# A change to a kernel

A Trainium2 kernel in raw Bass. Each change is traced through the code before it is run; then its result is given, and at the end why.

## The inputs

The reference program's inputs, by name, type and shape:

~~~text
x: float32 [8, 512, 2048]
ctx_4096: float32 [8, 512, 2048]
mask_Bx1x4096_ff1: float32 [8, 1, 2048]
g_xattn: float32 [1]
g_ffn: float32 [1]
L0_xattn_Wq: float32 [256, 512]
L0_xattn_bq: float32 [256]
L0_xattn_Wk: float32 [256, 512]
L0_xattn_bk: float32 [256]
L0_xattn_Wv: float32 [256, 512]
L0_xattn_bv: float32 [256]
L0_xattn_Wo: float32 [512, 256]
L0_xattn_bo: float32 [512]
L0_ffn_router_weight: float32 [64, 2048]
L0_ffn_router_bias: float32 [64]
L0_ffn_expert_bias: float32 [64, 2048]
~~~

## The kernel

This version passes the check below. Parts that the changes do not touch are left out, as marked.

~~~python
from contextlib import ExitStack
import concourse.bass as bass
from concourse import mybir
F32 = mybir.dt.float32
F32R = mybir.dt.float32r
BF16 = mybir.dt.bfloat16
F16 = mybir.dt.float16
ALU = mybir.AluOpType
ACT = mybir.ActivationFunctionType
AX = mybir.AxisListType
NB, D, S = 8, 512, 2048
DT = D // 128
E = 256
H, DH = 8, 32
W = 128
U = 256
NU = S // U
SB = S // 128
NX = 64
EPS = 1e-5
BIG = 1e9
QSCALE = 1.0 / float(DH) ** 0.5
def bf16_parts(v):
    import numpy as np
    parts, rest = [], np.float32(v)
    for _ in range(3):
        bits = np.array([rest], np.float32).view(np.uint32)
        bits = (bits + 0x7FFF + ((bits >> 16) & 1)) & np.uint32(0xFFFF0000)
        p = bits.view(np.float32)[0]
        parts.append(float(p))
        rest = np.float32(rest - p)
    return parts
SLOTS = dict(
    rows=-11.75, z32=-25.75, z_hi=-17.25, z_lo=-17.5, q=-11, q_ev=-12, k=-9, k_ev=-6.5,
    c_hi=-13.25, c_lo=-10.5, v=-10, v_ev=-6.75, v_gap=-5,
    S=0.5, top=2.75, exp=5.75, e_gap=1.25, tp=7.5, td=12.75, mv=13, PV=20.75, on=21.75,
    gelu=24, mg=5, ot_hi=25.25, ot_lo=29.25, WO=30, WO_gap=1.5, xt=32, x1=35.25, bn2=39.5,
    hT=39.75, hT_gap=0.25, ht_hi=42.25, ht_lo=44.5, R=49.75,
    turn=38.25, move=39.25, t_hi=45.25, t_lo=46.5, t_R=53.0, t_gap=0.25, late=16,
    norm2=25.25, c_base=28.75, L=33.25, LT=36.75, c_top=35.5, c_exp=37.25, c_w=41.25, c_sc=42.75, wT=40.5, wt_hi=41.25, wt_lo=42.5, mix=44.5, m_gap=0.25,
    sx=44.75, sx_gap=1.5, x2=46.5, rl=51.75, rl_gap=1,
    x_1=10.0, x_gap=3.75, bn1=74, bn1_gap=1.25, norm1=96.75,
)
ENDS = {
    ("exp", 1): 0, ("tp", 1): 0, ("td", 1): 0, ("mv", 1): 0, ("PV", 1): -3, ("on", 1): -3,
    ("gelu", 1): -3, ("ot_hi", 1): -3, ("ot_lo", 1): -5, ("WO", 1): -4, ("xt", 1): -4, ("x1", 1): -4,
    ("bn2", 1): -6, ("hT", 1): -6, ("ht_hi", 1): -6, ("ht_lo", 1): -6, ("R", 1): -6,
    ("gelu", 2): 0, ("ot_hi", 2): 0, ("ot_lo", 2): 0, ("WO", 2): 0, ("xt", 2): 0, ("x1", 2): 0,
    ("hT", 2): 0, ("ht_hi", 2): 0, ("ht_lo", 2): 0, ("hT", 3): 0, ("ht_hi", 3): 0, ("ht_lo", 3): 0, ("bn2", 3): 0, ("R", 3): 0,
}
NRW = 3
G_IDENT, G_HALF = 2, 6
V_SUM, V_PICK, V_SEL, V_ONES3, V_BQ = 2, 3, 3 + NRW, 4 + NRW, 5 + NRW
V_KEEP, V_SW = 4, 7
TA = 1
TURNED = 3
def gated_block_kernel(nc, x, ctx, mask, g_x, g_f, wqT, wkT, wvT, woT, bq, bk, bv, bo, wrT, rb, eb, out):
    with ExitStack() as st:
        def sb(name, shape, dt=F32):
            return st.enter_context(nc.sbuf_tensor(name, shape, dt))
        def pb(name):
            return st.enter_context(nc.psum_tensor(name, [128, 512], F32))
        def sem(name):
            return st.enter_context(nc.semaphore("s_" + name))
        def f32(ap):
            return ap.bitcast(F32)
        TU = NB * NU
        TP = 2 * TU
        NC, NV, NR, NO = 2, 4, 7, 3
        C = SLOTS
        X = [sb(f"X{i}", [128, DT, S]) for i in range(2)]
        wqk_hi = sb("wqk_hi", [128, DT, 2 * E], F32R)
        wqk_lo = sb("wqk_lo", [128, DT, 2 * E], F32R)
        wv_hi = sb("wv_hi", [128, DT, E], F32R)
        wv_lo = sb("wv_lo", [128, DT, E], F32R)
        wo_hi = sb("wo_hi", [128, 2, D], F32R)
        wo_lo = sb("wo_lo", [128, 2, D], F32R)
        wr2 = sb("wr2", [128, SB, 2 * NX], F32R)
        eb2 = sb("eb2", [128, S], F32R)
        z32 = sb("z32", [128, DT, U])
        z_hi = sb("z_hi", [128, DT, U], F32R)
        z_lo = sb("z_lo", [128, DT, U], F32R)
        cx = [sb(f"cx{i}", [128, DT, W]) for i in range(NC)]
        cx_hi = sb("cx_hi", [128, DT, W], F32R)
        cx_lo = sb("cx_lo", [128, DT, W], F32R)
        q32 = [sb(f"q32_{i}", [128, 2, U]) for i in range(2)]
        k32 = [sb(f"k32_{i}", [128, 2, U]) for i in range(2)]
        P = sb("P", [128, 16, W])
        T = sb("T", [128, 4, 20, 32])
        PT = sb("PT", [128, 4, 20, 32])
        v32 = [sb(f"v32_{i}", [128, E]) for i in range(NV)]
        nmx = [sb(f"nmx{i}", [128, 16]) for i in range(2)]
        den = [sb(f"den{i}", [128, 16]) for i in range(2)]
        rden = sb("rden", [128, 16])
        sel = [sb(f"sel{i}", [128, 4, W], BF16) for i in range(NRW)]
        pick = sb("pick", [128, 1])
        o32 = [sb(f"o32_{i}", [128, 2, U]) for i in range(NO)]
        ot_hi = sb("ot_hi", [128, 2, U], F32R)
        ot_lo = sb("ot_lo", [128, 2, U], F32R)
        hq = sb("hq", [128, 2, 4, DT * 32])
        hT = sb("hT", [128, 2, D])
        ht_hi = [sb(f"ht_hi{i}", [128, D], F32R) for i in range(2)]
        ht_lo = [sb(f"ht_lo{i}", [128, D], F32R) for i in range(2)]
        mg = [sb(f"mg{i}", [128, U]) for i in range(2)]
        ident = sb("ident", [128, 128])
        id2 = sb("id2", [128, NX])
        ones3 = sb("ones3", [128, 128], BF16)
        oneb = sb("oneb", [128, 128], BF16)
        xt = [sb(f"xt{i}", [128, 2, U]) for i in range(2)]
        cst = sb("cst", [128, 24])
        rbb = sb("rbb", [128, NX])
        bnst = sb("bnst", [128, DT, 4, 6])
        mv = sb("mv", [128, DT, 2])
        bn2 = sb("bn2", [128, DT, 4, 6])
        mv2 = sb("mv2", [128, DT, 2])
        ln1 = [sb(f"ln1_{i}", [128, 3, DT]) for i in range(2)]
        ln2 = sb("ln2", [128, 3, DT])
        L = sb("L", [128, D])
        swb = sb("swb", [128, NX])
        dm = sb("dm", [128, DT])
        lg = sb("lg", [128, DT, NX])
# ... lines 122 to 135 left out
        PR = pb("PR")
        BQ, BK, TG, TF, BV, BO = 0, 2, 4, 5, 6, 8
# ... lines 138 to 146 left out
        rows_d = nc.dram_tensor("rows_d", (3, 128, 128), BF16, kind="Internal").ap()
# ... lines 148 to 150 left out
        mflat = mask.rearrange("b o s -> (b o) s")
        sm_small, sm_wq, sm_wk, sm_wv, sm_mT, sm_wo = (sem("w_" + n) for n in ("x", "q", "k", "v", "mT", "o"))
        sm_rb, sm_wr, sm_eb, sm_rowsd = (sem("w_" + n) for n in ("rb", "r", "eb", "rows"))
        g_set, v_set, v_w, v_m, a_w, a_tg, pe_set = (sem(n) for n in (
            "g_set", "v_set", "v_w", "v_m", "a_w", "a_tg", "pe_set"))
        x_half = [sem(f"xh{t}") for t in range(DT)]
        x_in = [[sem(f"x{i}_{t}") for t in range(DT)] for i in range(2)]
        cx_in = [sem(f"cx{i}") for i in range(NC)]
        rows_in = [sem(f"rows{i}") for i in range(NRW)]
        mg_in = [sem(f"mg{i}") for i in range(2)]
        out_done = [sem(f"out{t}") for t in range(DT)]
        bn1_v, agg1_v, neg1_v, rstd1_g = (sem(n) for n in ("bn1", "agg1", "neg1", "rstd1"))
        st_a = sem("st")
        z32_g, zhi_a, zlo_g, qk_pe, q_a, k_v = (sem(n) for n in ("z32", "zhi", "zlo", "qk", "q", "k"))
        cxhi_a, cxlo_g, v_pe, v_a = (sem(n) for n in ("cxhi", "cxlo", "vpe", "v"))
        s_pe, nmx_v, exp_a, rden_v, tp_v, pv_pe, on_v = (sem(n) for n in ("S", "nmx", "exp", "rden", "tp", "PV", "on"))
        pt_in = sem("pt")
        gelu_a, othi_a, otlo_g, wo_pe, xt_v, x1_g = (sem(n) for n in ("gelu", "othi", "otlo", "WO", "xt", "x1"))
        bn2_v, agg2_v, neg2_v, rstd2_g, ht_pe, hthi_a, htlo_v, htlo_g, r_pe = (sem(n) for n in (
            "bn2", "agg2", "neg2", "rstd2", "hT", "hthi", "htlo", "htlo_g", "R"))
        turn_v = sem("turn")
        hT_in = sem("hT_in")
        l_a, lt_pe, dm_v, base_v, gate_v, lg_v, t8_v, neg_v, mr_v, sel_v, ex_a, w2_v, ac_v = (sem(n) for n in (
            "L", "LT", "dm", "base", "gate", "lg", "t8", "neg", "mr", "sel", "ex", "w2", "ac"))
        wm_v, wT_pe, wthi_a, wtlo_v, mix_pe, sx_a, x2_v = (sem(n) for n in (
            "wm", "wT", "wthi", "wtlo", "mix", "sx", "x2"))
        TICKS = range(-32 * 8, 8 * (128 * (NB + 1) + 96))
        TF0 = TU - TURNED
        SPLIT = -48
        LATE_V, LATE_A, NEXT_A, NEXT_V = 50, 24, -40, -49
        REST_V = 128 * (TU - 2) + 8 * 40
        def due(t, lag, slots=16, count=TU):
            n, r = divmod(t - round(8 * lag), round(8 * slots))
            return (n,) if r == 0 and 0 <= n < count else ()
        def end(name, u):
            return C[name] + ENDS.get((name, TU - u), 0)
        def units(t, name, gap=0):
            moved = [TU - back for n, back in ENDS if n == name and t == 128 * (TU - back) + round(8 * (end(n, TU - back) + gap))]
            return sorted(moved + [u for u in due(t, C[name] + gap) if (name, TU - u) not in ENDS])
        def batch(t, lag):
            return due(t, 128 + lag, 128, NB)
        def after(t, lag):
            return due(t, 128 + lag + C["late"], 128, NB - 1) + tuple(b for b in due(t, 128 + lag, 128, NB) if b == NB - 1)
        def o_parts(u):
            return (z_hi[:, 0:2, :], z_hi[:, 2:4, :]) if u == TU - 1 else (ot_hi, ot_lo)
        def x_loaded(b, t):
            return x_in[b % 2][t], 16 * (1 + 4 * (b // 2)) if b % 2 == 0 else 16 * 4 * (b // 2 + 1)
        def blocks(ap):
            return ap.rearrange("p (t a i) -> p a t i", t=DT, a=4)
        def by_block(ap):
            return ap.rearrange("p (a t i) -> p a t i", t=DT, a=4)
        def out_value(b):
            return 16 * 4 * (b + 1)
        block = st.enter_context(nc.Block())
        free = [(-10 ** 6, i, None, 0) for i in range(NR)]
        bank_of = {}
        def take(key, t, held, freed_by, n):
            at, i, last_reader, k = min(free)
            free.remove((at, i, last_reader, k))
            bank_of[key] = i, last_reader, k
            free.append((t + round(8 * held), i, freed_by, n))
        for t in TICKS:
            for u in due(t, C["S"]):
                for g in range(4):
                    take(("S", 4 * u + g), t, end("exp", u) + C["e_gap"] * (g + 1) - C["S"], exp_a, 4 * u + g + 1)
            for u in due(t, C["q"]):
                take(("q", u), t, C["q_ev"] - C["q"], q_a, u + 1)
            for u in due(t, C["k"]):
                take(("k", u), t, C["k_ev"] - C["k"], k_v, u + 1)
            for w in range(2):
                for u in due(t, (8 + C["v_gap"]) * w + C["v"]):
                    take(("v", 2 * u + w), t, C["v_ev"] - C["v"], v_a, 2 * u + w + 1)
# ... lines 223 to 227 left out
            for a in range(2):
                for u in units(t, "hT", C["hT_gap"] * a):
                    if u >= TF0:
                        take(("hT", 2 * u + a), t, end("ht_lo", u) - end("hT", u), htlo_v, 2 * (u - TF0) + a + 1)
            for b in after(t, C["LT"]):
                take(("LT", b), t, C["c_top"] - C["LT"], lg_v, b + 1)
# ... lines 234 to 238 left out
        def bank(kind, n):
            return ring[bank_of[kind, n][0]]
        @block.tensor
        def _(e):
            def keep_on(o, n):
                for _ in range(n):
                    e.matmul(o, wqk_hi[:, 0, 0:128], eb2[:, 0:512], True, True)
            def project(u, kind):
# ... lines 247 to 249 left out
                if u == 0:
                    e.wait_ge(v_w, 1 if kind == 0 else 4)
                if kind == 0:
                    e.wait_ge(zhi_a, u + 2 if u else 1)
                    e.wait_ge(zlo_g, u + 2 if u else 1)
                for m in range(2):
                    o = bank("qk"[kind], u)[:, m * U:(m + 1) * U]
# ... lines 257 to 302 left out
            def weigh(u):
# ... lines 304 to 306 left out
                e.wait_ge(v_a, 2 * u + 2)
                if u == TU - 1:
                    keep_on(bank("PV", u)[:], 2)
                e.wait_ge(pt_in, 256 * (u + 1))
                for w in range(2):
                    p = 2 * u + w
                    for m in range(2):
                        for g in range(4):
                            h = 4 * m + g
                            o = bank("PV", u)[32 * g:32 * g + 32, m * U + w * W:m * U + (w + 1) * W]
                            last = e.matmul(o, v32[p % NV][:, h * DH:(h + 1) * DH], PT[:, :, 4 * g + 2 * m + w, :], True, True)
                last.then_inc(pv_pe, 1)
            def project_out(u, j):
# ... lines 320 to 324 left out
                if j == 0:
                    if u >= TU - 2:
                        keep_on(bank("WO", 2 * u)[:], 4 if u == TU - 2 else 1)
                    e.wait_ge(otlo_g, u + 1)
                o_hi, o_lo = o_parts(u)
# ... lines 330 to 338 left out
            def r_turn(u, a):
                n = 2 * u + a
                b, c = divmod(u, NU)
                _, freed, k = bank_of["hT", n]
                if freed:
                    e.wait_ge(freed, k)
                if a == 0:
                    if u >= TU - 2:
                        keep_on(bank("hT", n)[:], 5 if u == TU - 2 else 3)
                    if u < TU - 1:
                        e.wait_ge(x1_g, 2 * (u + 1))
                for t in range(DT):
                    if u == TU - 1 and a == 0 and t % 2 == 0:
                        e.wait_ge(x1_g, 2 * u + 1 + t // 2)
                    last = e.transpose(bank("hT", n)[:, t * 128:(t + 1) * 128],
                                       X[b % 2][:, t, c * U + a * 128:c * U + (a + 1) * 128], ident[:])
                last.then_inc(ht_pe, 1)
            def r_mm(u, a):
# ... lines 357 to 361 left out
                if c == 0 and a == 0 and b:
                    e.wait_ge(l_a, b)
                if u < TF0:
                    e.wait_ge(htlo_g, n + 1)
                else:
                    e.wait_ge(htlo_v, n - 2 * TF0 + 1)
                e.matmul(PR[:], wr2[:, 2 * c + a, :], ht_hi[a][:], c == 0 and a == 0, False)
                e.matmul(PR[:], wr2[:, 2 * c + a, :], ht_lo[a][:], False, c == NU - 1 and a == 1).then_inc(r_pe, 1)
            def c_turn(b):
                _, freed, k = bank_of["LT", b]
                if freed:
                    e.wait_ge(freed, k)
                if b == NB - 1:
                    keep_on(bank("LT", b)[:], 3)
                e.wait_ge(l_a, b + 1)
                for t in range(DT):
                    last = e.matmul(bank("LT", b)[:, t * NX:(t + 1) * NX], L[:, t * 128:(t + 1) * 128], id2[:], True, True)
                last.then_inc(lt_pe, 1)
            def w_turn(b):
                _, freed, k = bank_of["wT", b]
                if freed:
                    e.wait_ge(freed, k)
                if b == NB - 1:
                    keep_on(bank("wT", b)[:], 20)
                e.wait_ge(w2_v, b + 1)
                for t in range(DT):
                    last = e.transpose(bank("wT", b)[:, t * 128:(t + 1) * 128], w2[:, t, :, :].rearrange("p a x -> p (a x)"), ident[:])
                last.then_inc(wT_pe, 1)
# ... lines 390 to 403 left out
            for t in TICKS:
# ... lines 405 to 422 left out
                for a in range(2):
                    for u in units(t, "hT", C["hT_gap"] * a):
                        if u >= TF0:
                            r_turn(u, a)
                    for u in due(t, C["t_R"] + C["t_gap"] * a, count=TF0):
                        r_mm(u, a)
                    for u in units(t, "R", C["hT_gap"] * a):
                        if u >= TF0:
                            r_mm(u, a)
                for b in after(t, C["LT"]):
# ... lines 433 to 439 left out
        def _(e):
            def load_ctx(p):
                b, w = divmod(p, S // W)
                if p >= NC:
                    e.wait_ge(cxlo_g, p - NC + 1)
                e.dma_start(cx[p % NC][:], cv[b][:, :, w * W:(w + 1) * W]).then_inc(cx_in[p % NC], 16)
            def load_weight(u):
                b, c = divmod(u, NU)
                if u >= 2:
                    e.wait_ge(xt_v, 2 * (u - 1))
                e.dma_start(mg[u % 2][:], mflat[b:b + 1, c * U:(c + 1) * U].to_broadcast([128, U])).then_inc(mg_in[u % 2], 16)
            def load_rows(u):
                if u >= NRW:
                    e.wait_ge(s_pe, u - NRW + 1)
                elif u == 0:
                    e.wait_ge(sm_rowsd, 16)
                    e.wait_ge(v_set, V_SEL)
                for g in range(4):
                    e.dma_start(sel[u % NRW][32 * g + 12:32 * g + 15, :, :].rearrange("k (m w) i -> k m (w i)", m=2),
                                rows_d[:, 2 * u:2 * u + 2, :].rearrange("k w i -> k (w i)").unsqueeze(1).to_broadcast(
                                    [3, 2, U])).then_inc(rows_in[u % NRW], 16)
            def move_p(u):
                e.wait_ge(tp_v, 5 * (u + 1))
                if u:
                    e.wait_ge(on_v, u)
                for b in range(4):
                    for a in range(4):
                        e.dma_start(PT[32 * b:32 * b + 32, a, :, :], T[32 * a:32 * a + 32, b, :, :]).then_inc(pt_in, 16)
            def move_h(u):
                e.wait_ge(turn_v, u + 1)
                if u:
                    e.wait_ge(htlo_g, 2 * u)
                for a in range(4):
                    for q in range(4):
                        e.dma_start(hT[32 * q:32 * q + 32, :, a * 128:(a + 1) * 128],
                                    hq[32 * a:32 * a + 32, :, q, :]).then_inc(hT_in, 16)
            def load_x(b, t, c):
                if b >= 2:
                    e.wait_ge(out_done[t], out_value(b - 2))
                e.dma_start(X[b % 2][:, t, c * 512:(c + 1) * 512],
                            xv[b, t, :, c * 512:(c + 1) * 512]).then_inc(x_in[b % 2][t], 16)
            def store(b, t, c):
                e.wait_ge(x2_v, (b * DT + t) * 4 + c + 1)
                e.dma_start(ov[b, t, :, c * 512:(c + 1) * 512], X[b % 2][:, t, c * 512:(c + 1) * 512]).then_inc(out_done[t], 16)
            for t in range(DT):
                e.dma_start(X[0][:, t, 0:1024], xv[0, t, :, 0:1024]).then_inc(x_half[t], 16)
                e.dma_start(X[0][:, t, 1024:S], xv[0, t, :, 1024:S]).then_inc(x_in[0][t], 16)
                if t == 1:
                    e.dma_start(mT, mflat.rearrange("b (w i) -> (b w) i", i=128)).then_inc(sm_mT, 16)
            xl, k = x_loaded(0, 2)
            e.wait_ge(xl, k)
            e.dma_start(wst[:, :, 0:E], wqT.rearrange("(k p) n -> p k n", p=128)).then_inc(sm_wq, 16)
            e.dma_start(wst[:, :, E:2 * E], wkT.rearrange("(k p) n -> p k n", p=128)).then_inc(sm_wk, 16)
            e.dma_start(wvst, wvT.rearrange("(k p) n -> p k n", p=128)).then_inc(sm_wv, 16)
            for p in range(NC):
                load_ctx(p)
            e.wait_ge(v_m, V_KEEP)
            e.dma_start(rows_d.rearrange("k p i -> p k i"), keep).then_inc(sm_rowsd, 16)
            e.dma_start(wost, woT.rearrange("(k p) n -> p k n", p=128)).then_inc(sm_wo, 16)
            e.dma_start(rbb[:], rb[None, :].to_broadcast([128, NX])).then_inc(sm_rb, 16)
            e.dma_start(wrst, wrT.rearrange("(k p) n -> p k n", p=128)).then_inc(sm_wr, 16)
            e.dma_start(ebst[0:NX, :], eb).then_inc(sm_eb, 16)
            e.dma_start(ebst[NX:128, :], eb).then_inc(sm_eb, 16)
            for t in TICKS:
                for u in due(t, C["rows"]):
                    load_rows(u)
                for u in due(t, C["mg"]):
                    load_weight(u)
                for u in units(t, "mv"):
                    move_p(u)
                for u in due(t, C["move"], count=TF0):
                    move_h(u)
                for w in range(2):
                    for u in due(t, (8 + C["v_gap"]) * w + C["c_lo"]):
                        if 2 * u + w + NC < TP:
                            load_ctx(2 * u + w + NC)
                for i in range(16):
                    for b in after(t, C["x2"] + C["m_gap"] * i):
                        store(b, i // 4, i % 4)
                    for b in after(t, C["rl"] + C["rl_gap"] * i):
                        if b + 2 < NB:
                            load_x(b + 2, i // 4, i % 4)
                for i in due(t, C["x_1"], C["x_gap"], 16):
                    if i == 0:
                        e.wait_ge(v_w, 8)
                        e.wait_ge(sm_rowsd, 16)
                        e.wait_ge(v_m, V_SW)
                    load_x(1, i // 4, i % 4)
            for t in range(DT):
                e.wait_ge(out_done[t], out_value(NB - 1))
        @block.scalar
        def _(e):
            def z_high(u):
                e.wait_ge(qk_pe, 2 * u)
                e.wait_ge(z32_g, u + 2)
                e.activation(z_hi[:], z32[:], ACT.Copy).then_inc(zhi_a, 1)
            def q_full(u):
                if u >= 2:
                    e.wait_ge(s_pe, u - 1)
                if u == 0:
                    e.wait_ge(v_set, V_BQ)
                e.wait_ge(qk_pe, 2 * u + 1)
                e.activation(q32[u % 2][:, 0, :], bank("q", u)[:, 0:U], ACT.Identity, bias=cst[:, BQ:BQ + 1])
                e.activation(q32[u % 2][:, 1, :], bank("q", u)[:, U:2 * U], ACT.Identity,
                             bias=cst[:, BQ + 1:BQ + 2]).then_inc(q_a, 1)
            def c_high(p):
                if p:
                    e.wait_ge(v_pe, p)
                e.wait_ge(cx_in[p % NC], 16 * (p // NC + 1))
                e.activation(cx_hi[:], cx[p % NC][:], ACT.Copy).then_inc(cxhi_a, 1)
            def v_full(p):
                if p >= NV and p % 2 == 0:
                    e.wait_ge(pv_pe, (p - NV) // 2 + 1)
                e.wait_ge(v_pe, p + 1)
                e.activation(v32[p % NV][:], bank("v", p)[:, 0:E], ACT.Copy).then_inc(v_a, 1)
            def expo(u, g):
                if g == 0:
                    if u:
                        e.wait_ge(tp_v, 5 * u)
                    e.wait_ge(nmx_v, 4 * (u + 1))
                for k in range(4):
                    n = 4 * g + k
                    last = e.activation(P[:, n, :], bank("S", 4 * u + g)[:, k * W:(k + 1) * W], ACT.Exp,
                                        bias=nmx[u % 2][:, n:n + 1], accum_out=den[u % 2][:, n:n + 1])
                last.then_inc(exp_a, 1)
            def gelu(u):
                e.wait_ge(on_v, u + 1)
                for m in range(2):
                    last = e.activation(o32[u % NO][:, m, :], o32[u % NO][:, m, :], ACT.Gelu, bias=cst[:, BV + m:BV + m + 1])
                last.then_inc(gelu_a, 1)
            def o_high(u):
                if u == TU - 1:
                    e.wait_ge(qk_pe, 2 * TU)
                elif u:
                    e.wait_ge(wo_pe, 2 * u)
                e.wait_ge(gelu_a, u + 1)
                e.activation(o_parts(u)[0][:], o32[u % NO][:], ACT.Copy).then_inc(othi_a, 1)
            def r_high(u, a):
                n = 2 * u + a
                if u:
                    e.wait_ge(r_pe, n - 1)
                if u < TF0:
                    if a == 0:
                        e.wait_ge(hT_in, 256 * (u + 1))
                    e.activation(ht_hi[a][:], hT[:, a, :], ACT.Copy).then_inc(hthi_a, 1)
                else:
                    e.wait_ge(ht_pe, n - 2 * TF0 + 1)
                    e.activation(by_block(ht_hi[a][:]), blocks(bank("hT", n)[:]), ACT.Copy).then_inc(hthi_a, 1)
            def c_logits(b):
                if b:
                    e.wait_ge(lt_pe, b)
                e.wait_ge(r_pe, 2 * NU * (b + 1))
                e.activation(blocks(L[:]), by_block(PR[:]), ACT.Copy).then_inc(l_a, 1)
            def c_exp(b):
                e.wait_ge(neg_v, b + 1)
                for t in range(DT):
                    last = e.activation(ex[:, t, :], lg[:, t, :], ACT.Exp, bias=sc[:, t, 0:1], accum_out=sc[:, t, 1:2])
                last.then_inc(ex_a, 1)
            def w_high(b):
                if b:
                    e.wait_ge(mix_pe, 16 * b)
                e.wait_ge(wT_pe, b + 1)
                e.activation(wt_hi[:], bank("wT", b)[:].rearrange("p (q t) -> p q t", q=DT), ACT.Copy).then_inc(wthi_a, 1)
            def scale_x(b, t):
                if t == 0:
                    e.wait_ge(ac_v, b + 1)
                pieces = (slice(0, 512), slice(512, S)) if b == NB - 1 and t == 0 else (slice(0, S),)
                for cols in pieces:
                    xs = X[b % 2][:, t, cols]
                    e.activation(xs, xs, ACT.Identity, bias=sc[:, t, 7:8], scale=sc[:, t, 6:7]).then_inc(sx_a, 1)
# ... lines 610 to 623 left out
            e.wait_ge(st_a, 2)
            e.activation(nm0[:], acc[:, 0:1], ACT.Copy, scale=-1.0 / S).then_inc(st_a, 1)
            e.activation(mv[:, TA, 0:1], acc[:, 0:1], ACT.Copy, scale=1.0 / S).then_inc(st_a, 1)
            e.wait_ge(st_a, 3)
            e.activation(z32[:].rearrange("p t i -> p (t i)").bitcast(BF16), X[0][:, TA, :], ACT.Square, bias=nm0[:],
                         accum_out=acc[:, 1:2]).then_inc(st_a, 1)
            e.wait_ge(st_a, 5)
            e.activation(mv[:, TA, 1:2], acc[:, 1:2], ACT.Copy, scale=1.0 / S).then_inc(st_a, 1)
            e.wait_ge(sm_wq, 16)
            e.activation(wqk_hi[:, :, 0:E], wst[:, :, 0:E], ACT.Copy, scale=QSCALE).then_inc(a_w, 1)
            for i, h in enumerate((slice(0, 2), slice(2, 4))):
                e.wait_ge(z32_g, 1 + i)
                e.activation(z_hi[:, h, :], z32[:, h, :], ACT.Copy).then_inc(zhi_a, 1)
            e.wait_ge(sm_wk, 16)
            e.activation(wqk_hi[:, :, E:2 * E], wst[:, :, E:2 * E], ACT.Copy).then_inc(a_w, 1)
            e.wait_ge(sm_wv, 16)
            e.activation(wv_hi[:], wvst, ACT.Copy).then_inc(a_w, 1)
            e.wait_ge(sm_small, 96)
            e.activation(cst[:, TG:TG + 2], cst[:, TG:TG + 2], ACT.Tanh).then_inc(a_tg, 1)
            for t in TICKS:
                if t == SPLIT:
                    e.wait_ge(sm_wr, 16)
                    e.activation(wr2[:, :, 0:NX], wrst, ACT.Copy).then_inc(a_w, 1)
                if t == LATE_A:
                    e.wait_ge(v_w, 6)
                    e.activation(wo_hi[:], wost, ACT.Copy).then_inc(a_w, 1)
                    e.wait_ge(sm_eb, 32)
                    e.activation(eb2[:], ebst, ACT.Copy, scale=cst[:, TF:TF + 1]).then_inc(a_w, 1)
                if t == NEXT_A:
                    z_high(1)
# ... lines 654 to 671 left out
                for a in range(2):
                    for u in due(t, C["t_hi"] + C["t_gap"] * a, count=TF0):
                        r_high(u, a)
                    for u in units(t, "ht_hi", C["hT_gap"] * a):
                        if u >= TF0:
                            r_high(u, a)
                for b in after(t, C["L"]):
# ... lines 679 to 687 left out
        def _(e):
            def k_full(u):
                if u >= 2:
                    e.wait_ge(s_pe, u - 1)
                e.wait_ge(qk_pe, 2 * u + 2)
                e.tensor_tensor(k32[u % 2][:], bank("k", u)[:].rearrange("p (m i) -> p m i", m=2),
                                cst[:, BK:BK + 2].unsqueeze(2).to_broadcast([128, 2, U]), ALU.add).then_inc(k_v, 1)
            def top(u):
                if u >= 2:
                    e.wait_ge(exp_a, 4 * (u - 1))
                e.wait_ge(s_pe, u + 1)
                for g in range(4):
                    e.tensor_reduce(nmx[u % 2][:, 4 * g:4 * g + 4], bank("S", 4 * u + g)[:].rearrange("p (k j) -> p k j", k=4),
                                    AX.X, ALU.max, negate=True).then_inc(nmx_v, 1)
            def turn_p(u, g):
                if u and g == 0:
                    e.wait_ge(pt_in, 256 * u)
                e.wait_ge(exp_a, 4 * u + g + 1)
                e.transpose(T[:, :, 4 * g:4 * g + 4, :].rearrange("p b k i -> p k b i"),
                            P[:, 4 * g:4 * g + 4, :].rearrange("p k (b j) -> p k b j", b=4)).then_inc(tp_v, 1)
            def turn_d(u):
                e.wait_ge(exp_a, 4 * (u + 1))
                e.reciprocal(rden[:], den[u % 2][:]).then_inc(rden_v, 1)
                e.wait_ge(rden_v, u + 1)
                e.transpose(T[:, :, 16:20, :], rden[:].rearrange("p (b k) -> p b k", b=4).unsqueeze(3).to_broadcast([128, 4, 4, 32])).then_inc(tp_v, 1)
            def divide(u):
                if u >= NO:
                    e.wait_ge(otlo_g, u - NO + 1)
                e.wait_ge(pv_pe, u + 1)
                e.tensor_tensor(o32[u % NO][:].rearrange("p m (w a i) -> p (m w) a i", w=2, a=4),
                                bank("PV", u)[:].rearrange("p (k a i) -> p k a i", k=4, a=4),
                                PT[:, :, 16:20, :].rearrange("p a k i -> p k a i"), ALU.mult).then_inc(on_v, 1)
            def weigh_out(u, j):
                n = 2 * u + j
                if n >= 2:
                    e.wait_ge(x1_g, n - 1)
                if j == 0:
                    e.wait_ge(mg_in[u % 2], 16 * (u // 2 + 1))
                e.wait_ge(wo_pe, n + 1)
                for q_ in range(2):
                    t = 2 * j + q_
                    last = e.scalar_tensor_tensor(out=xt[j][:, q_, :], in0=bank("WO", n)[:, q_ * U:(q_ + 1) * U],
                                                  scalar=cst[:, BO + t:BO + t + 1], in1=mg[u % 2][:], op0=ALU.add, op1=ALU.mult)
                last.then_inc(xt_v, 1)
            def stats2(b, r, tiles=range(DT)):
                if b and r == 0:
                    e.wait_ge(agg2_v, DT * b)
                last_unit = b * NU + 2 * r + 1
                if last_unit < TU - 1:
                    e.wait_ge(x1_g, 2 * (last_unit + 1))
                for t in tiles:
                    if last_unit == TU - 1 and t % 2 == 0:
                        e.wait_ge(x1_g, 2 * last_unit + 1 + t // 2)
                    e.bn_stats(bn2[:, t, r, :], X[b % 2][:, t, r * 512:(r + 1) * 512]).then_inc(bn2_v, 1)
            def norm2(b):
                e.wait_ge(bn2_v, 16 * (b + 1))
                for t in range(DT):
                    e.bn_aggr(mv2[:, t, :], bn2[:, t, :, :].rearrange("p a c -> p (a c)")).then_inc(agg2_v, 1)
                if b:
                    e.wait_ge(ac_v, b)
                e.wait_ge(agg2_v, DT * (b + 1))
                e.tensor_scalar(ln2[:, 0, :], mv2[:, :, 0], -1.0, None, ALU.mult).then_inc(neg2_v, 1)
                e.tensor_scalar(ln2[:, 1, :], mv2[:, :, 1], EPS, None, ALU.add).then_inc(neg2_v, 1)
            def turn_h(u):
                if u:
                    e.wait_ge(hT_in, 256 * u)
                b, c = divmod(u, NU)
                e.wait_ge(x1_g, 2 * (u + 1))
                e.transpose(hq[:].rearrange("p w q (t i) -> p (w q) t i", t=DT),
                            X[b % 2][:, :, c * U:(c + 1) * U].rearrange("p t (c i) -> p c t i", i=32)).then_inc(turn_v, 1)
            def r_low(u, a):
                n = 2 * u + a
                e.wait_ge(r_pe, n - 1)
                e.wait_ge(hthi_a, n + 1)
                e.tensor_tensor(by_block(ht_lo[a][:]), blocks(bank("hT", n)[:]), by_block(f32(ht_hi[a][:])),
                                ALU.subtract).then_inc(htlo_v, 1)
            def c_base(b):
                if b == 0:
                    e.wait_ge(sm_rb, 16)
                    e.wait_ge(sm_small, 96)
                e.wait_ge(neg2_v, 2 * b + 2)
                e.wait_ge(rstd2_g, b + 1)
                e.tensor_tensor(dm[:], ln2[:, 0, :], ln2[:, 2, :], ALU.mult).then_inc(dm_v, 1)
                e.tensor_scalar(gate[:, 0, :], ln2[:, 2, :], cst[:, TF:TF + 1], None, ALU.mult).then_inc(dm_v, 1)
                e.wait_ge(dm_v, 2 * b + 2)
                e.tensor_tensor(gate[:, 1, :], gate[:, 0, :], ln2[:, 0, :], ALU.mult).then_inc(gate_v, 1)
                for t in range(DT):
                    last = e.scalar_tensor_tensor(out=lr[:, t, :], in0=swb[:], scalar=dm[:, t:t + 1], in1=rbb[:],
                                                  op0=ALU.mult, op1=ALU.add)
                last.then_inc(base_v, 1)
# ... lines 778 to 797 left out
            def c_weights(b):
                e.wait_ge(ex_a, b + 1)
                e.reciprocal(sc[:, :, 3:4], sc[:, :, 1:2]).then_inc(wm_v, 1)
                e.wait_ge(sel_v, b + 1)
                e.tensor_tensor(ex[:], ex[:], lr[:], ALU.mult).then_inc(wm_v, 1)
                if b:
                    e.wait_ge(wT_pe, b)
                e.wait_ge(wm_v, 4 * b + 2)
                e.tensor_tensor(w2[:], ex[:].unsqueeze(2).to_broadcast([128, DT, 2, NX]),
                                sc[:, :, 3:4].unsqueeze(3).to_broadcast([128, DT, 2, NX]), ALU.mult).then_inc(w2_v, 1)
            def c_scale(b):
                e.wait_ge(w2_v, b + 1)
                e.tensor_reduce(sc[:, :, 5:6], w2[:, :, 0, :], AX.X, ALU.add).then_inc(wm_v, 1)
                e.wait_ge(gate_v, b + 1)
                e.wait_ge(wm_v, 4 * b + 3)
                e.tensor_tensor(sc[:, :, 4:5], sc[:, :, 5:6], gate[:, 0, :].unsqueeze(2), ALU.mult).then_inc(wm_v, 1)
                e.tensor_tensor(sc[:, :, 7:8], sc[:, :, 5:6], gate[:, 1, :].unsqueeze(2), ALU.mult)
                e.wait_ge(wm_v, 4 * b + 4)
                e.tensor_scalar(sc[:, :, 6:7], sc[:, :, 4:5], 1.0, None, ALU.add).then_inc(ac_v, 1)
            def w_low(b):
                if b:
                    e.wait_ge(mix_pe, 16 * b)
                e.wait_ge(wthi_a, b + 1)
                e.tensor_tensor(wt_lo[:], bank("wT", b)[:].rearrange("p (q t) -> p q t", q=DT), f32(wt_hi[:]),
                                ALU.subtract).then_inc(wtlo_v, 1)
            def add_mix(b, t, c):
                i = (b * DT + t) * 4 + c
                xs = X[b % 2][:, t, c * 512:(c + 1) * 512]
                if c == 0:
                    e.wait_ge(sx_a, b * DT + t + 1 + (b == NB - 1 and t > 0))
                elif b == NB - 1 and t == 0 and c == 1:
                    e.wait_ge(sx_a, b * DT + 2)
                e.wait_ge(mix_pe, i + 1)
                e.tensor_tensor(xs, xs, bank("mix", i)[:], ALU.add).then_inc(x2_v, 1)
            def input_stats(b, t, r):
                if b == 0 and r == 0:
                    e.wait_ge(x_half[t], 16)
                if r == (0 if b else 2):
                    if b and t == 0:
                        e.wait_ge(agg1_v, DT * b - 1)
                    xl, k = x_loaded(b, t)
                    e.wait_ge(xl, k)
                e.bn_stats(bnst[:, t, r, :], X[b % 2][:, t, r * 512:(r + 1) * 512]).then_inc(bn1_v, 1)
# ... lines 841 to 863 left out
            def q_low(m):
                cols = slice(m * 128, (m + 1) * 128)
                e.scalar_tensor_tensor(out=wqk_lo[:, :, cols], in0=wst[:, :, cols], scalar=QSCALE,
                                       in1=f32(wqk_hi[:, :, cols]), op0=ALU.mult, op1=ALU.subtract).then_inc(v_w, 1)
            for t in range(DT):
                if t != TA:
                    for r in range(4):
                        input_stats(0, t, r)
                else:
                    e.wait_ge(sm_mT, 16)
                    e.tensor_scalar(mneg, mT, 0.0, 1.0, ALU.is_gt, ALU.subtract).then_inc(v_m, 1)
                    e.wait_ge(v_m, 1)
                    for k, part in enumerate(bf16_parts(BIG)):
# ... lines 877 to 887 left out
            for i, h in enumerate((slice(0, 2), slice(2, 4))):
                e.wait_ge(zhi_a, 1 + i)
                e.tensor_tensor(z_lo[:, h, :], z32[:, h, :], f32(z_hi[:, h, :]), ALU.subtract).then_inc(zlo_g, 1)
            q_low(1)
            e.wait_ge(sm_small, 96)
            e.tensor_scalar(cst[:, BQ:BQ + 2], cst[:, BQ:BQ + 2], QSCALE, None, ALU.mult).then_inc(v_set, 1)
            e.wait_ge(a_w, 3)
            e.tensor_tensor(wv_lo[:], wvst, f32(wv_hi[:]), ALU.subtract).then_inc(v_w, 1)
            e.wait_ge(a_w, 2)
            e.tensor_tensor(wqk_lo[:, :, E:2 * E], wst[:, :, E:2 * E], f32(wqk_hi[:, :, E:2 * E]), ALU.subtract).then_inc(v_w, 1)
            e.wait_ge(sm_wr, 16)
            e.tensor_reduce(wrs[:], wrst.rearrange("p k n -> p n k"), AX.X, ALU.add).then_inc(v_m, 1)
            for t in TICKS:
                if t == SPLIT:
                    e.wait_ge(a_w, 4)
                    e.tensor_tensor(wr2[:, :, NX:2 * NX], wrst, f32(wr2[:, :, 0:NX]), ALU.subtract).then_inc(v_w, 1)
                    e.wait_ge(a_tg, 1)
                    e.tensor_scalar(cst[:, BO:BO + 4], cst[:, BO:BO + 4], cst[:, TG:TG + 1], None, ALU.mult).then_inc(v_m, 1)
# ... lines 906 to 909 left out
                if t == NEXT_V:
                    e.wait_ge(qk_pe, 2)
                    e.wait_ge(zhi_a, 3)
                    e.tensor_tensor(z_lo[:], z32[:], f32(z_hi[:]), ALU.subtract).then_inc(zlo_g, 1)
                if t == LATE_V:
                    e.wait_ge(a_w, 5)
                    e.tensor_tensor(wo_lo[:], wost, f32(wo_hi[:]), ALU.subtract).then_inc(v_w, 1)
                    e.wait_ge(a_w, 6)
                    e.scalar_tensor_tensor(out=eb2[NX:128, :], in0=ebst[NX:128, :], scalar=cst[NX:128, TF:TF + 1],
                                           in1=f32(eb2[NX:128, :]), op0=ALU.mult, op1=ALU.subtract).then_inc(v_w, 1)
                for u in due(t, C["top"]):
                    top(u)
# ... lines 922 to 933 left out
                for u in units(t, "bn2"):
                    if u % 2:
                        stats2(u // NU, u % NU // 2, range(2) if u == TU - 3 else range(DT))
                if t == REST_V:
                    stats2(NB - 1, NU // 2 - 2, range(2, DT))
                for b in batch(t, C["norm2"]):
                    norm2(b)
                for a in range(2):
                    for u in units(t, "ht_lo", C["hT_gap"] * a):
                        if u >= TF0:
                            r_low(u, a)
                for u in due(t, C["turn"], count=TF0):
                    turn_h(u)
                for b in batch(t, C["c_base"]):
# ... lines 948 to 968 left out
        def _(e):
            def z_full(u):
                b, c = divmod(u, NU)
                ln = ln1[b % 2]
                e.wait_ge(rstd1_g, b + 1)
                e.wait_ge(zlo_g, u + 1)
                for t in range(DT):
                    last = e.tensor_scalar(z32[:, t, :], X[b % 2][:, t, c * U:(c + 1) * U], ln[:, 0, t:t + 1],
                                           ln[:, 2, t:t + 1], ALU.add, ALU.mult)
                last.then_inc(z32_g, 1)
            def z_low(u):
                e.wait_ge(qk_pe, 2 * u)
                e.wait_ge(zhi_a, u + 2)
                e.tensor_tensor(z_lo[:], z32[:], f32(z_hi[:]), ALU.subtract).then_inc(zlo_g, 1)
            def c_low(p):
                if p:
                    e.wait_ge(v_pe, p)
                e.wait_ge(cxhi_a, p + 1)
                e.tensor_tensor(cx_lo[:], cx[p % NC][:], f32(cx_hi[:]), ALU.subtract).then_inc(cxlo_g, 1)
            def add_x(u, j):
                b, c = divmod(u, NU)
                xs = X[b % 2][:, 2 * j:2 * j + 2, c * U:(c + 1) * U]
                e.wait_ge(xt_v, 2 * u + j + 1)
                e.tensor_tensor(xs, xs, xt[j][:], ALU.add).then_inc(x1_g, 1)
            def o_low(u):
                e.wait_ge(othi_a, u + 1)
                o_hi, o_lo = o_parts(u)
                e.tensor_tensor(o_lo[:], o32[u % NO][:], f32(o_hi[:]), ALU.subtract).then_inc(otlo_g, 1)
            def r_low(u, a):
                n = 2 * u + a
                if u:
                    e.wait_ge(r_pe, n - 1)
                e.wait_ge(hthi_a, n + 1)
                e.tensor_tensor(ht_lo[a][:], hT[:, a, :], f32(ht_hi[a][:]), ALU.subtract).then_inc(htlo_g, 1)
            def norm2(b):
                e.wait_ge(neg2_v, 2 * (b + 1))
                e.tensor_tensor(ln2[:, 2, :], ln2[:, 1, :], half[:], ALU.pow).then_inc(rstd2_g, 1)
            def input_norm(b):
                ln = ln1[b % 2]
                e.wait_ge(neg1_v, 2 * (b + 1))
                e.tensor_tensor(ln[:, 2, :], ln[:, 1, :], half[:], ALU.pow).then_inc(rstd1_g, 1)
            e.memset(ident[:], 0.0).then_inc(g_set, 1)
            e.wait_ge(g_set, 1)
            e.affine_select(out=ident[:], in_=ident[:], compare_op=ALU.not_equal, fill=1.0, base=0,
                            pattern=[[-1, 128]], channel_multiplier=1).then_inc(g_set, 1)
            e.memset(id2[:], 0.0).then_inc(g_set, 1)
            e.wait_ge(g_set, 3)
            e.affine_select(out=id2[:], in_=id2[:], compare_op=ALU.not_equal, fill=1.0, base=0,
                            pattern=[[-1, NX]], channel_multiplier=1).then_inc(g_set, 1)
            e.wait_ge(g_set, 4)
            e.affine_select(out=id2[:], in_=id2[:], compare_op=ALU.not_equal, fill=1.0, base=-NX,
                            pattern=[[-1, NX]], channel_multiplier=1).then_inc(g_set, 1)
            e.memset(half[:], -0.5).then_inc(g_set, 1)
            input_norm(0)
            for t in TICKS:
# ... lines 1024 to 1038 left out
                for a in range(2):
                    for u in due(t, C["t_lo"] + C["t_gap"] * a, count=TF0):
                        r_low(u, a)
                for b in batch(t, C["norm2"]):
# ... lines 1043 to 1045 left out
def kernel(x, ctx_4096, mask_Bx1x4096_ff1, g_xattn, g_ffn, L0_xattn_Wq, L0_xattn_bq, L0_xattn_Wk, L0_xattn_bk,
# ... lines 1047 to 1051 left out
    def c(a):
        return np.ascontiguousarray(np.asarray(a))
    arrays = {
        "x": c(x), "ctx": c(ctx_4096), "mask": c(mask_Bx1x4096_ff1), "g_x": c(g_xattn), "g_f": c(g_ffn),
# ... lines 1056 to 1062 left out
    args = [nc.dram_tensor("in_" + n, a.shape, mybir.dt.from_np(a.dtype), kind="ExternalInput").ap()
            for n, a in arrays.items()]
    args.append(nc.dram_tensor("out_y", (NB, D, S), F32, kind="ExternalOutput").ap())
    gated_block_kernel(nc, *args)
    r = run_bass_kernel_spmd(nc, [{"in_" + n: a for n, a in arrays.items()}], core_ids=[0])
    return r.results[0]["out_y"]
~~~

## The check

Each version is built for the chip and then run in the instruction-level simulator with its race detector on. The run must end, and the outputs must be finite and agree with the reference within bounds. A version can fail by a data race, a semaphore race, a deadlock, NaN or inf, wrong values, a read of memory that it has not written, or a refusal by the build. The simulator fills memory that was never written with NaN and refuses most reads of bytes that still belong to an earlier tile.

## Change 1, to the kernel above

~~~diff
--- before.py
+++ after.py
@@ -36,7 +36,7 @@
     S=0.5, top=2.75, exp=5.75, e_gap=1.25, tp=7.5, td=12.75, mv=13, PV=20.75, on=21.75,
     gelu=24, mg=5, ot_hi=25.25, ot_lo=29.25, WO=30, WO_gap=1.5, xt=32, x1=35.25, bn2=39.5,
     hT=39.75, hT_gap=0.25, ht_hi=42.25, ht_lo=44.5, R=49.75,
-    turn=38.25, move=39.25, t_hi=45.25, t_lo=46.5, t_R=53.0, t_gap=0.25, late=16,
+    turn=58, t_hi=66, t_lo=68, t_R=72, t_gap=0.25, late=16,
     norm2=25.25, c_base=28.75, L=33.25, LT=36.75, c_top=35.5, c_exp=37.25, c_w=41.25, c_sc=42.75, wT=40.5, wt_hi=41.25, wt_lo=42.5, mix=44.5, m_gap=0.25,
     sx=44.75, sx_gap=1.5, x2=46.5, rl=51.75, rl_gap=1,
     x_1=10.0, x_gap=3.75, bn1=74, bn1_gap=1.25, norm1=96.75,
@@ -53,7 +53,7 @@
 V_SUM, V_PICK, V_SEL, V_ONES3, V_BQ = 2, 3, 3 + NRW, 4 + NRW, 5 + NRW
 V_KEEP, V_SW = 4, 7
 TA = 1
-TURNED = 3
+HLAG = 3
 def gated_block_kernel(nc, x, ctx, mask, g_x, g_f, wqT, wkT, wvT, woT, bq, bk, bv, bo, wrT, rb, eb, out):
     with ExitStack() as st:
         def sb(name, shape, dt=F32):
@@ -86,8 +86,8 @@
         q32 = [sb(f"q32_{i}", [128, 2, U]) for i in range(2)]
         k32 = [sb(f"k32_{i}", [128, 2, U]) for i in range(2)]
         P = sb("P", [128, 16, W])
-        T = sb("T", [128, 4, 20, 32])
-        PT = sb("PT", [128, 4, 20, 32])
+        T = sb("T", [128, 4, 28, 32])
+        PT = sb("PT", [128, 4, 28, 32])
         v32 = [sb(f"v32_{i}", [128, E]) for i in range(NV)]
         nmx = [sb(f"nmx{i}", [128, 16]) for i in range(2)]
         den = [sb(f"den{i}", [128, 16]) for i in range(2)]
@@ -97,8 +97,6 @@
         o32 = [sb(f"o32_{i}", [128, 2, U]) for i in range(NO)]
         ot_hi = sb("ot_hi", [128, 2, U], F32R)
         ot_lo = sb("ot_lo", [128, 2, U], F32R)
-        hq = sb("hq", [128, 2, 4, DT * 32])
-        hT = sb("hT", [128, 2, D])
         ht_hi = [sb(f"ht_hi{i}", [128, D], F32R) for i in range(2)]
         ht_lo = [sb(f"ht_lo{i}", [128, D], F32R) for i in range(2)]
         mg = [sb(f"mg{i}", [128, U]) for i in range(2)]
@@ -169,13 +167,12 @@
         bn2_v, agg2_v, neg2_v, rstd2_g, ht_pe, hthi_a, htlo_v, htlo_g, r_pe = (sem(n) for n in (
             "bn2", "agg2", "neg2", "rstd2", "hT", "hthi", "htlo", "htlo_g", "R"))
         turn_v = sem("turn")
-        hT_in = sem("hT_in")
         l_a, lt_pe, dm_v, base_v, gate_v, lg_v, t8_v, neg_v, mr_v, sel_v, ex_a, w2_v, ac_v = (sem(n) for n in (
             "L", "LT", "dm", "base", "gate", "lg", "t8", "neg", "mr", "sel", "ex", "w2", "ac"))
         wm_v, wT_pe, wthi_a, wtlo_v, mix_pe, sx_a, x2_v = (sem(n) for n in (
             "wm", "wT", "wthi", "wtlo", "mix", "sx", "x2"))
         TICKS = range(-32 * 8, 8 * (128 * (NB + 1) + 96))
-        TF0 = TU - TURNED
+        TF0 = TU - HLAG
         SPLIT = -48
         LATE_V, LATE_A, NEXT_A, NEXT_V = 50, 24, -40, -49
         REST_V = 128 * (TU - 2) + 8 * 40
@@ -199,6 +196,8 @@
             return ap.rearrange("p (t a i) -> p a t i", t=DT, a=4)
         def by_block(ap):
             return ap.rearrange("p (a t i) -> p a t i", t=DT, a=4)
+        def turned(w):
+            return PT[:, :, 20 + 4 * w:24 + 4 * w, :]
         def out_value(b):
             return 16 * 4 * (b + 1)
         block = st.enter_context(nc.Block())
@@ -458,21 +457,18 @@
                     e.dma_start(sel[u % NRW][32 * g + 12:32 * g + 15, :, :].rearrange("k (m w) i -> k m (w i)", m=2),
                                 rows_d[:, 2 * u:2 * u + 2, :].rearrange("k w i -> k (w i)").unsqueeze(1).to_broadcast(
                                     [3, 2, U])).then_inc(rows_in[u % NRW], 16)
-            def move_p(u):
+            def move(u):
                 e.wait_ge(tp_v, 5 * (u + 1))
                 if u:
                     e.wait_ge(on_v, u)
+                if u > HLAG:
+                    e.wait_ge(htlo_g, 2 * (u - HLAG))
+                n = 28 if u >= HLAG else 20
+                if u >= HLAG:
+                    e.wait_ge(turn_v, u - HLAG + 1)
                 for b in range(4):
                     for a in range(4):
-                        e.dma_start(PT[32 * b:32 * b + 32, a, :, :], T[32 * a:32 * a + 32, b, :, :]).then_inc(pt_in, 16)
-            def move_h(u):
-                e.wait_ge(turn_v, u + 1)
-                if u:
-                    e.wait_ge(htlo_g, 2 * u)
-                for a in range(4):
-                    for q in range(4):
-                        e.dma_start(hT[32 * q:32 * q + 32, :, a * 128:(a + 1) * 128],
-                                    hq[32 * a:32 * a + 32, :, q, :]).then_inc(hT_in, 16)
+                        e.dma_start(PT[32 * b:32 * b + 32, a, 0:n, :], T[32 * a:32 * a + 32, b, 0:n, :]).then_inc(pt_in, 16)
             def load_x(b, t, c):
                 if b >= 2:
                     e.wait_ge(out_done[t], out_value(b - 2))
@@ -506,9 +502,7 @@
                 for u in due(t, C["mg"]):
                     load_weight(u)
                 for u in units(t, "mv"):
-                    move_p(u)
-                for u in due(t, C["move"], count=TF0):
-                    move_h(u)
+                    move(u)
                 for w in range(2):
                     for u in due(t, (8 + C["v_gap"]) * w + C["c_lo"]):
                         if 2 * u + w + NC < TP:
@@ -580,8 +574,8 @@
                     e.wait_ge(r_pe, n - 1)
                 if u < TF0:
                     if a == 0:
-                        e.wait_ge(hT_in, 256 * (u + 1))
-                    e.activation(ht_hi[a][:], hT[:, a, :], ACT.Copy).then_inc(hthi_a, 1)
+                        e.wait_ge(pt_in, 256 * (u + HLAG + 1))
+                    e.activation(by_block(ht_hi[a][:]), turned(a), ACT.Copy).then_inc(hthi_a, 1)
                 else:
                     e.wait_ge(ht_pe, n - 2 * TF0 + 1)
                     e.activation(by_block(ht_hi[a][:]), blocks(bank("hT", n)[:]), ACT.Copy).then_inc(hthi_a, 1)
@@ -749,12 +743,11 @@
                 e.tensor_scalar(ln2[:, 0, :], mv2[:, :, 0], -1.0, None, ALU.mult).then_inc(neg2_v, 1)
                 e.tensor_scalar(ln2[:, 1, :], mv2[:, :, 1], EPS, None, ALU.add).then_inc(neg2_v, 1)
             def turn_h(u):
-                if u:
-                    e.wait_ge(hT_in, 256 * u)
+                e.wait_ge(pt_in, 256 * (u + HLAG))
                 b, c = divmod(u, NU)
                 e.wait_ge(x1_g, 2 * (u + 1))
-                e.transpose(hq[:].rearrange("p w q (t i) -> p (w q) t i", t=DT),
-                            X[b % 2][:, :, c * U:(c + 1) * U].rearrange("p t (c i) -> p c t i", i=32)).then_inc(turn_v, 1)
+                e.transpose(T[:, :, 20:28, :].rearrange("p q (w t) i -> p w q t i", w=2),
+                            X[b % 2][:, :, c * U:(c + 1) * U].rearrange("p t (w q i) -> p w q t i", w=2, q=4)).then_inc(turn_v, 1)
             def r_low(u, a):
                 n = 2 * u + a
                 e.wait_ge(r_pe, n - 1)
@@ -999,7 +992,7 @@
                 if u:
                     e.wait_ge(r_pe, n - 1)
                 e.wait_ge(hthi_a, n + 1)
-                e.tensor_tensor(ht_lo[a][:], hT[:, a, :], f32(ht_hi[a][:]), ALU.subtract).then_inc(htlo_g, 1)
+                e.tensor_tensor(by_block(ht_lo[a][:]), turned(a), by_block(f32(ht_hi[a][:])), ALU.subtract).then_inc(htlo_g, 1)
             def norm2(b):
                 e.wait_ge(neg2_v, 2 * (b + 1))
                 e.tensor_tensor(ln2[:, 2, :], ln2[:, 1, :], half[:], ALU.pow).then_inc(rstd2_g, 1)
~~~

### Trace

1. The diff, hunk by hunk.
- SLOTS: `turn` 38.25 to 58, `move` dropped, `t_hi` 45.25 to 66, `t_lo` 46.5 to 68, `t_R` 53.0 to 72. `L`, `LT`, `late` and the ENDS table stay as they were.
- `TURNED` is renamed `HLAG`, still 3, so `TF0` = 64 - 3 = 61.
- `T` and `PT` grow from 20 to 28 in dim 2. `hq`, `hT` and the semaphore `hT_in` go.
- `turned(w)` is a view of PT columns 20:28, four per half.
- `move_p` and `move_h` become `move(u)`, with added waits on `htlo_g` and `turn_v`.
- ACT `r_high`, DVE `turn_h` and GpSimd `r_low` use T/PT and `pt_in` instead.

2. Space. T and PT each gain 4*8*32*4 = 4096 bytes per partition, 8192 in all. `hq` (2*4*128*4 = 4096) and `hT` (2*512*4 = 4096) free 8192. Net growth is zero.

3. Is the T slot free when `turn_h(u)` writes it? It waits `pt_in` at 256*(u+3), so moves 0..u+2 have landed. Move u+3 is the one that carries the data. It waits `turn_v` at (u+3)-3+1 = u+1. For u=0, move(3) waits `turn_v` 1; for u=60, move(63) waits 61, and `count=TF0` gives exactly 61 turns. On DVE `turn_h(u)` stands at slot 16u+58, and `turn_d(u+3)`, which completes `tp_v` 5*(u+4), stands at 16u+60.75. The move stands at 16u+61, so no cycle lies here.

4. Can move(k+4) overwrite `turned` before both readers finish? It waits `htlo_g` at 2*(k+1). That count needs `r_low(k,1)`, and each `r_low` waits `hthi_a` at n+1. Both readers of unit k are covered. The count on `pt_in` is unambiguous too: move(u) needs `tp_v` 5*(u+1), and `turn_p(u)` waits for `pt_in` 256*u first. The full multiple of 16 per DMA is therefore in before the next move issues, as the Trainium skill's page "DMA: Bandwidth & Descriptors" requires.

5. Layout. T index 20+4w+t at block q receives rows 32a+i from X columns (w, q, i). The DMA sends source block a, slot q=b to PT partitions 32b, index a. `turned(w)` is then [p, a, t, i], and `by_block(ht_hi)` is p, a, t, i. The shapes agree at [128,4,4,32], and the destination partitions hold position 32q+i inside half w. `T[32a.., b, 0:n, :]` keeps partitions in dim 0. The values look right and the operands are in SBUF, so GpSimd may read them.

6. The slots moved much later; do the consumers that stayed put still follow in program order? Each engine's stream is written by walking TICKS, so a smaller tick stands earlier in the queue. `r_high(u,0)` for u < 61 is at tick 8*66 + 128u = 528 + 128u. For the last unit of batch 0, u=7, that is 528 + 896 = 1424.

7. The ACT consumer is `c_logits(b)`, called under `for b in after(t, C["L"])`. `after` gives `due(t, 128 + lag + late, 128, NB-1)`, with lag 33.25 and late 16: slot 177.25, tick 1418 for b=0. So ACT meets `c_logits(0)` at 1418, before `r_high(7,0)` at 1424. Before the change `r_high(7,0)` stood at 362 + 896 = 1258, well ahead.

8. What does `c_logits(0)` need? `e.wait_ge(r_pe, 2 * NU * (b + 1))` is `r_pe` >= 16. The increments to `r_pe` come from `r_mm`, one per call, in units 0..7 and halves 0 and 1. The fifteenth is `r_mm(7,0)`, PE tick 576 + 896 = 1472. Its wait for u < TF0 is `e.wait_ge(htlo_g, n + 1)`, n=14, hence `htlo_g` >= 15.

9. `htlo_g` 15 is raised only by GpSimd `r_low(7,0)`, which waits `e.wait_ge(hthi_a, n + 1)` = 15. `hthi_a` 15 is raised only by ACT `r_high(7,0)`. Earlier calls gave 14: unit 6 is at ticks 1296 and 1298. `r_high(7,0)` is behind `c_logits(0)` in ACT's own stream, and the engine queue is in order for ACT. So ACT waits for PE, PE for GpSimd, GpSimd for ACT. Could another increment fill `r_pe` to 16? Every PE `r_mm` for unit 7 or later needs `htlo_g` at 15 or more, so `r_pe` stays at 14. The cycle closes on every schedule.

10. Is the same inversion present at the tail? `r_high(61,0)` via ENDS `("ht_hi", 3): 0` is at slot 976+42.25 = 1018.25, while `r_high(60,0)` is at 960+66 = 1026. `r_high(61,0)` waits `r_pe` >= 121, which normally needs `r_mm(60,0)`; but PE has `r_mm(61,0)` at 1025.75 before `r_mm(60,0)` at 1032, and it waits `htlo_v` 1. DVE `r_low(61,0)` waits `r_pe` 121 as well. That is a second cycle, met much later.

11. Does anything fail before tick 1418? The T/PT traffic of steps 3 to 5 is ordered in the first trips. `turn_h(0)` waits `x1_g` 2 and `pt_in` 768; `x1` of unit 0 stands at slot 35.25 and move(2) at 45, before slot 58. Left-out lines in `r_mm` come ahead of the printed waits and cannot remove them.

12. Weighing. The data path through T and PT holds. The late slots place ACT's `c_logits(0)` ahead of the `r_high(7,...)` calls it depends on, and the run is expected to stop there, in the first batch, whatever the timing. The forecast is a deadlock.

Verdict before the run: it deadlocks (chance of passing: 2 in 100).

### Result

The version deadlocked.

~~~text
DeadlockException: Deadlock detected!
simulate(): machine quiescent with 35 timeline(s) still parked — deadlock:
  core 0 I-11325: parked on SemWait { wait: SyncWait { sync_type: semaphore, id: 152, ant_name: Some("s_cxlo"), wait_mode: sem_ge_imm, wait_value: Some(25), wait_reg: None }, receive_overhead_ns: 0 }
  core 0 I-13940: parked on SemWait { wait: SyncWait { sync_type: semaphore, id: 177, ant_name: Some("s_R"), wait_mode: sem_ge_imm, wait_value: Some(16), wait_reg: None }, receive_overhead_ns: 8 }
  core 0 I-17100: parked on SemWait { wait: SyncWait { sync_type: semaphore, id: 180, ant_name: Some("s_LT"), wait_mode: sem_ge_imm, wait_value: Some(1), wait_reg: None }, receive_overhead_ns: 7 }
[cut]
~~~

## Trying a fix

Steps 7 to 9 found this fault: `s_R` at 16 is the wait of `c_logits(0)`. Step 10's tail inversion is the same slip. `HLAG` 2 lets the data ride move(u+2) at slot 16u+45, so `turn` and the three readers can stand early enough for both.

~~~diff
--- before.py
+++ after.py
@@ -37,5 +37,5 @@
     gelu=24, mg=5, ot_hi=25.25, ot_lo=29.25, WO=30, WO_gap=1.5, xt=32, x1=35.25, bn2=39.5,
     hT=39.75, hT_gap=0.25, ht_hi=42.25, ht_lo=44.5, R=49.75,
-    turn=58, t_hi=66, t_lo=68, t_R=72, t_gap=0.25, late=16,
+    turn=38.25, t_hi=50, t_lo=51.25, t_R=57.75, t_gap=0.25, late=16,
     norm2=25.25, c_base=28.75, L=33.25, LT=36.75, c_top=35.5, c_exp=37.25, c_w=41.25, c_sc=42.75, wT=40.5, wt_hi=41.25, wt_lo=42.5, mix=44.5, m_gap=0.25,
     sx=44.75, sx_gap=1.5, x2=46.5, rl=51.75, rl_gap=1,
@@ -54,5 +54,5 @@
 V_KEEP, V_SW = 4, 7
 TA = 1
-HLAG = 3
+HLAG = 2
 def gated_block_kernel(nc, x, ctx, mask, g_x, g_f, wqT, wkT, wvT, woT, bq, bk, bv, bo, wrT, rb, eb, out):
     with ExitStack() as st:
~~~

`r_high(7,1)` now stands at slot 162.25 and `r_mm(7,1)` at 170, both before `c_logits(0)` at 177.25. At the tail `r_mm(61,1)` at 1034 precedes `r_high(62,0)` at 1034.25. The turn at 38.25 follows `x1` and precedes the move at 45; the printed waits scale with `HLAG`. `TF0` becomes 62, which shifts late bank choices. Left-out lines and a race the deadlock hid remain the risk; a pass is likely. Chance of passing: 85 in 100.

The patched version passed the check.

The pass bears out the new slots and `HLAG` together; no run tested either hunk alone, and the patched version was not run on a chip. It cures the fault: the carried turn stays. One unit of lag is given up, as is the late `turn`. "the three readers" is false: `r_high` and `r_low` read `turned`, while `r_mm` reads `ht_hi` and `ht_lo`.

## Why change 1 failed

In a stream written in tick order, a per-batch consumer must stand behind the last unit's producer on each engine it shares with one. ACT breaks this as traced, and PE breaks it too: `c_turn(0)`, under `after(t, C["LT"])`, stands at 8*(128+36.75+16) = 1446, ahead of `r_mm(7,0)` at 1472. It waits `l_a` 1, which only `c_logits(0)` raises. So PE stops before `r_mm(7,0)`, and this alone closes a cycle between ACT and PE.

Before the change `r_high(7,1)` stood at 1260 and `r_mm(7,1)` at 1322, ahead of both 1418 and 1446. The patch restores that order, with `r_mm(7,1)` at 1360.

The deciding rule is the code's queue order and waits. The Trainium skill's page "PSUM — Partial Sum Buffer" calls the ScalarE queue strict FIFO, so a chip would hang too (not run).

The trace in hindsight. The forecast was right. Steps 7 to 9 decided it; 1418 against 1424 and `r_pe` 14 against 16 recount correctly.

Step 9 is false in "Every PE `r_mm` for unit 7 or later needs `htlo_g` at 15 or more": units 61 to 63 wait `htlo_v`. They stand behind `r_mm(7,0)` on PE, so the cycle remains. Steps 8 and 9 also miss that PE's own stream is inverted, so step 9's "PE for GpSimd" is false too: PE halts at `c_turn(0)`, waiting for ACT, before it comes to the `htlo_g` wait.

The second cycle in step 10 follows from the code but was never reached. The patched version lacks it: `r_high(61,1)` is at 8210 before `r_high(62,0)` at 8274, and `r_mm(61,1)` at 8272 before `r_mm(62,0)` at 8334.

Part of `r_mm` is left out; step 11 correctly says that lines there cannot remove the printed waits.

To carry over. When a change delays slots in a statically ordered schedule, compute for the last unit of the first batch whether every producer still precedes, on its own engine, the per-batch consumer whose slot did not move. Check the same order where the tail units switch to other slots.
